# A change to a kernel

A Trainium2 kernel in raw Bass. Each change is traced through the code before it is run; then its result is given, and at the end why.

## The inputs

From the reference program:

~~~python
kernel_name = 'mk_gnn_preln_d2_gnn_r64_27f813'
~~~

The reference program's inputs, by name, type and shape:

~~~text
x: float32 [256, 1024]
src: int32 [8448]
dst: int32 [8448]
edge_weight: float32 [8448]
L0_gnn_W_hh: float32 [2048, 1024]
L0_gnn_b_hh: float32 [1024]
L0_gnn_W_oo: float32 [2048, 1024]
L0_gnn_b_oo: float32 [1024]
L0_gnn_W_ho: float32 [2048, 1024]
L0_gnn_b_ho: float32 [1024]
L0_gnn_W_a: float32 [1024, 1]
L0_gnn_b_a: float32 [1]
L0_gnn_W_hn: float32 [2048, 1024]
L0_gnn_b_hn: float32 [1024]
L0_gnn_W_on: float32 [2048, 1024]
L0_gnn_b_on: float32 [1024]
L1_gnn_bias: float32 [1024]
~~~

## The kernel

This version passes the check below. Parts that the changes do not touch are left out, as marked.

~~~python
import concourse.bass as bass
from concourse import mybir
from contextlib import ExitStack
P = 128
N = 256
NT = N // P
D = 1024
KC = D // P
HALF = 512
E = 8448
ET = E // P
NH = 64
# ... lines 13 to 40 left out
NP = 11
NQ = 8
RING = 9
WRING = 6
# ... lines 45 to 65 left out
ROW_SLOT = ROWS_AT % NP
HN_AT = ROWS_AT + NT
HN_IN_GP = 4
HN_SLOT = [(HN_AT + k) % NP for k in range(HN_IN_GP)]
BREP_AT = HN_AT + HN_IN_GP
BREP_SLOT = BREP_AT % NP
BIASES = 5
LOW0 = 32
NEG = -3.0e38
EPS = 1e-5
TAIL = (0, 1)
# ... lines 77 to 81 left out
Q_LAST = [max(i for i, place in enumerate(Q_PLACE) if place == p) for p in range(NQ + MORE_Q)]
FREED_Q = Q_LAST[1]
# ... lines 84 to 95 left out
def gnn_block(nc, x, edge_ids, edge_w, weights, bias_rows, w_a, b_a, l1_bias, out):
# ... lines 97 to 100 left out
    h_rows = nc.dram_tensor("h_rows", (N, D), f32, kind="Internal").ap()
    p_ho = nc.dram_tensor("p_ho", (N, D), f32, kind="Internal").ap()
    q_ho = nc.dram_tensor("q_ho", (N, D), f32, kind="Internal").ap()
    p_oo = nc.dram_tensor("p_oo", (N, D), f32, kind="Internal").ap()
    q_oo = nc.dram_tensor("q_oo", (N, D), f32, kind="Internal").ap()
    by_tile = lambda t: t.rearrange("(a p) d -> p a d", p=P)
    ctx = ExitStack()
    with ctx:
        sb = lambda name, shape, dt: ctx.enter_context(nc.sbuf_tensor(name, shape, dt))
        pb = lambda name, shape, dt: ctx.enter_context(nc.psum_tensor(name, shape, dt))
        sem = lambda name: ctx.enter_context(nc.semaphore(name))
        def shared(*makes):
            with ExitStack() as part:
                return [part.enter_context(nc.sbuf_tensor(*m)) for m in makes]
        _, hsT = shared(("t_low", [P, 2, NT, D], f32), ("hsT", [P, 2, KC, P], f32))
        x1, AT, Wd, h2, h2T = shared(("x1", [P, NT, D], f32), ("AT", [P, NT, N], f32), ("Wd", [P, NT, N], f32),
                                     ("h2", [P, NT, N], f32), ("h2T", [P, NT, N], f32))
        T = sb("T", [P, 3, NT, D], f32)
        W = sb("W", [P, WSLOTS, D], f32)
# ... lines 120 to 128 stand in the diff
        RL = sb("RL", [P, LRING, 2, N], f32r)
        xs, h = shared(("xs", [P, NT, D], f32), ("h", [P, NT, D], f32))
        _, hs = shared(("gp_low", [P, NP - 2, D], f32), ("hs", [P, 2, D], f32))
        Gp = sb("Gp", [P, NP, D], f32)
        top_w = [Gp[:, slot, :] for slot in LAST_SLOT]
        hn_pairs = [Gp[:, slot:slot + 2, :] for slot in HN_SLOT[::2]]
        hn_pairs += [W[:, s:s + 2, :] for s in [(TOPS + 2 * LAST_TOP + n) % WSLOTS for n in range(0, KC - HN_IN_GP, 2)]]
        hn_w = [pair[:, i, :] for pair in hn_pairs for i in range(2)]
        q_place = [Gq[:, n, :] for n in range(NQ)] + [T[:, n // 2, n % 2, :] for n in range(MORE_Q)]
        rows_h = Gp[:, ROW_SLOT:ROW_SLOT + NT, :]
        brep = Gp[:, BREP_SLOT, :]
        wa = sb("wa", [P, D], f32)
        biases = sb("biases", [LOW0 + 32, D], f32r)
# ... lines 142 to 146 left out
        selk = sb("selk", [LOW0 + 32, 3 * NH], f32r)
# ... lines 148 to 150 left out
        zero = sb("zero", [P, HALF], bf16)
        bar = sb("bar", [P, 1], f32)
        st = sb("st", [P, NT, 2, 6], f32)
        mv = sb("mv", [P, NT, 2], f32)
# ... lines 155 to 158 left out
        minus = sb("minus", [P, 1], f32)
        unit = sb("unit", [P, 1], f32)
        warm = sb("warm", [P, 1], f32)
        lg = sb("lg", [P, 2, LOT], f32)
        lgh = sb("lgh", [P, 2, LOT], f32r)
        lgl = sb("lgl", [P, 2, LOT], f32)
        ew = sb("ew", [P, ET], f32)
        brow, = shared(("brow", [LOW0 + 32, D], f32))
        few = sb("few", [P, 2, NT, N], f32)
        pre_f, = shared(("pre_f", [P, 3, D], f32))
# ... lines 169 to 177 stand in the diff
        A = sb("A", [P, NT, N], f32)
        den = sb("den", [P, NT], f32)
        pre_pairs = [pre_f[:, 1:3, :], pre_l[:, :, :]]
        pre_pairs += [Gq[:, HALVES + n:HALVES + n + 2, :] for n in range(0, PRE_GQ, 2)] + [T[:, 1, :, :]]
        pre = [pair[:, i, :] for pair in pre_pairs for i in range(2)]
        psG = pb("psG", [P, 4, HALF], f32)
        psB = pb("psB", [P, 2, HALF], f32)
        psA = pb("psA", [P, NT, N], f32)
        psW = pb("psW", [P, NT, N], f32)
        lower, upper = slice(0, NH), slice(NH, P)
        psC = psB[:, 0, :].rearrange("p (c n) -> p c n", n=N)
        psF = psB[:, 1, :].rearrange("p (c n) -> p c n", n=N)
        psS = psB[:, 0, N:N + 2 * 6]
        whole = lambda ps: ps[:, :, :].rearrange("p c n -> p (c n)")
        hT_banks = [psB[:, 0, :], psB[:, 1, :], whole(psA), whole(psW)]
        s_x = [[sem(f"x_in{t}{half}") for half in range(2)] for t in range(NT)]
        s_zero, s_hip, s_hd = sem("zero_made"), sem("first_w_high_made"), sem("h_last_half_made")
        s_ids, s_ew, s_wa, s_small = map(sem, ("ids_in", "ew_in", "wa_in", "small_in"))
        s_w0, s_w = sem("first_w_in"), [sem(f"w_in{i}") for i in range(WPAIRS)]
        s_pre = [sem(f"early_w_in{n}") for n in range(PRE // 2)]
        s_hi, s_lo, s_wused = sem("w_high_made"), sem("w_low_made"), sem("w_used")
        s_lb, s_const, s_eps, s_pool = sem("l1_bias_in"), sem("const_made"), sem("eps_made"), sem("pool_step")
        s_idf = sem("ids_as_float")
        s_hst, s_hg = sem("h_stored"), [sem("hsrc_in"), sem("hdst_in")]
        s_tab = [sem("p_ho_stored"), sem("q_ho_stored"), sem("p_oo_stored"), sem("q_oo_stored")]
        s_gp = [sem(f"p_rows{i}") for i in range(NP)]
        s_gq = [sem(f"q_rows{i}") for i in range(NQ + MORE_Q)]
        s_sum, s_used = sem("rows_added"), sem("rows_used")
        s_v = sem("vector_step")
        s_h, s_hT, s_hTc, s_hTl, s_hTf = sem("h_made"), sem("hT_made"), sem("hT_high"), sem("hT_low"), sem("hT_copied")
        s_hsT, s_hsTc = sem("hsT_made"), sem("hsT_copied")
        s_evac = sem("unit_copied")
        s_ewh, s_bh, s_bl = sem("weights_high"), sem("biases_high"), sem("biases_low")
        s_hhc = sem("first_kind_copied")
        s_hh, s_lgh, s_lgl = sem("hh_logit"), sem("logits_high"), sem("logits_low")
        s_ohs, s_ohd = sem("src_onehot"), sem("dst_onehot")
        s_wprod, s_lprod = sem("weight_products"), sem("logit_products")
        s_counted, s_placed = sem("edges_counted"), sem("logits_placed")
        s_few, s_Lfew = sem("few_counts_copied"), sem("few_logits_copied")
        s_ef, s_exf = sem("few_exp_in"), sem("few_exp_out")
# ... lines 218 to 224 stand in the diff
        s_var, s_sd, s_nb = sem("var1"), sem("std1"), sem("norm1")
        s_half, s_evd = sem("first_rows_ready"), sem("odd_banks_copied")
        s_cm, s_fewc = sem("counts_guarded"), sem("few_counted")
        s_hn, s_hr = [sem(f"hn_weights_in{j}") for j in range(KC // 2)], sem("rows_again")
        s_top = [sem(f"last_top_in{n}") for n in range(len(LAST_SLOT))]
        s_selk = sem("kinds_of_rows")
        s_zT, s_zTc, s_stp, s_sts = sem("sumsT_made"), sem("sumsT_copied"), sem("piece_stats"), sem("stats_moved")
# ... lines 232 to 234 left out
        def _(sp):
            for t in range(NT):
                for half in range(2):
                    cols = slice(half * HALF, (half + 1) * HALF)
                    sp.dma_start(xs[:, t, cols], by_tile(x)[:, t, cols]).then_inc(s_x[t][half], 16)
            def chunk_pair(j):
                return weights[j * P:(j + 1) * P, :].rearrange("p (i d) -> p i d", d=D)
# ... lines 242 to 257 left out
            sp.dma_start(bar[:, :], b_a.broadcast_to((P, 1))).then_inc(s_small, 16)
# ... lines 259 to 261 left out
            for j in range(WPAIRS, TOPS // 2 + LATE_TOP):
# ... lines 263 to 269 left out
                elif j == WPAIRS + 2:
                    load_pre(1)
                    sp.dma_start(wa[:, :], w_a.broadcast_to((P, D))).then_inc(s_wa, 16)
# ... lines 273 to 281 left out
            def load_last(n):
                sp.wait_ge(s_used, FREED + n + 1)
                sp.dma_start(top_w[n], chunk_pair((TOPS + PRE) // 2 + LAST_TOP + n // 2)[:, n % 2, :]
                             ).then_inc(s_top[n], 16)
            def load_hn(j):
                if 2 * j < HN_IN_GP:
                    sp.wait_ge(s_used, HN_AT + 2 * j + 2)
# ... lines 289 to 291 left out
            sp.wait_ge(s_sum, LATE_TILES)
            load_top(LATE_TOP)
            sp.wait_ge(s_sum, LAST_TILES)
            for n in range(len(LAST_SLOT)):
                load_last(n)
            sp.wait_ge(s_sum, HN_TILES)
            sp.wait_ge(s_hst, 16)
            sp.wait_ge(s_used, ROWS_AT + NT)
# ... lines 300 to 313 stand in the diff
                sp.dma_start(out[rows, HALF:D], x1[place_of, 0, HALF:D]).then_inc(s_out, 16)
            sp.wait_ge(s_ylo, 2)
            sp.dma_start(out[P:N, N:D], x1[:, 1, N:D]).then_inc(s_out, 16)
            for n, t in enumerate(TAIL):
                sp.wait_ge(s_o, n + 1)
                sp.dma_start(by_tile(out)[:, t, 0:N], x1[:, t, 0:N]).then_inc(s_out, 16)
            sp.wait_ge(s_out, 16 * (2 * NT + 2))
        @block.gpsimd
        def _(pool):
            nc.gpsimd.memset(epst[:, :], EPS).then_inc(s_eps, 1)
            nc.gpsimd.memset(zero[:, :], 0.0).then_inc(s_zero, 1)
            nc.gpsimd.memset(minus[:, :], -1.0)
            nc.gpsimd.memset(unit[:, :], 1.0)
# ... lines 327 to 349 left out
            def p_rows(i):
                if i >= NP:
                    pool.wait_ge(s_used, i - NP + 1)
# ... lines 353 to 363 left out
            def q_rows(i):
                if Q_TURN[i]:
                    pool.wait_ge(s_sum, max(j for j in range(i) if Q_PLACE[j] == Q_PLACE[i]) + 1)
# ... lines 367 to 389 left out
        def _(act):
            act.wait_ge(s_eps, 1)
            nc.scalar.activation(warm[:, :], epst[:, :], ACT.Sqrt)
            def spread(t):
                act.wait_ge(s_var, t + 1)
                nc.scalar.activation(sd[:, t:t + 1], mv[:, t, 1:2], ACT.Sqrt, bias=epst[:, 0:1]).then_inc(s_sd, 1)
            def h_half(t, half):
                act.wait_ge(s_nb, t + 1)
                cols = slice(half * HALF, (half + 1) * HALF)
                nc.scalar.activation(h[:, t, cols], xs[:, t, cols], ACT.Relu, bias=nb[:, t:t + 1],
                                     scale=rs[:, t:t + 1]).then_inc(s_h, 1)
# ... lines 401 to 405 left out
            def high(q):
# ... lines 407 to 409 left out
                nc.scalar.copy(Wh[:, q % HALVES, :], W[:, q % WSLOTS, :]).then_inc(s_hi, 1)
# ... lines 411 to 413 left out
            def evac_even(unit):
                if unit:
                    act.wait_ge(s_tab[0], 32)
                for t in range(NT):
                    if t == 0:
                        act.wait_ge(s_half, unit + 1)
                    else:
                        act.wait_ge(s_wused, (unit + 1) * KC)
                    nc.scalar.copy(T[:, 0, t, 0:HALF], psG[:, 2 * t, :]).then_inc(s_evac, 1)
                    act.wait_ge(s_evac, 2 * unit + t + 1)
                    act.wait_ge(s_evd, 2 * unit + t + 1)
                    act.dma_start(by_tile((p_ho, q_ho)[unit])[:, t, :], T[:, 0, t, :]).then_inc(s_tab[unit], 16)
            def evac(jobs, table):
                act.wait_ge(s_wused, jobs)
                for b in range(2 * NT):
                    nc.scalar.copy(T[:, table, b // 2, b % 2 * HALF:(b % 2 + 1) * HALF], psG[:, b, :]
                                   ).then_inc(s_evac, 1)
            def store(copied, table, dram, stored):
                act.wait_ge(s_evac, copied)
                act.dma_start(by_tile(dram), T[:, table, :, :]).then_inc(stored, 16)
            for b in range(4):
# ... lines 435 to 437 left out
                nc.scalar.copy(hTh[:, 2 * b:2 * b + 2, :], hT_banks[b].rearrange("p (k n) -> p k n", n=N)
                               ).then_inc(s_hTc, 1)
            highs(4, 6)
            for b in range(4):
                act.wait_ge(s_hTl, b + 1)
                nc.scalar.copy(hT[:, 2 * b:2 * b + 2, :], hT_banks[b].rearrange("p (k n) -> p k n", n=N)
                               ).then_inc(s_hTf, 1)
            act.wait_ge(s_ew, 16)
            nc.scalar.copy(ewh[:, :], ew[:, :]).then_inc(s_ewh, 1)
            act.wait_ge(s_small, 48)
# ... lines 448 to 453 stand in the diff
            for r in range(4):
                highs(KC + 4 + r, KC + 5 + r)
                act.wait_ge(s_hsT, r + 1)
                nc.scalar.copy(hsT[:, r // 2, 4 * (r % 2):4 * (r % 2) + 4, :],
                               psB[:, r % 2, :].rearrange("p (k e) -> p k e", e=P)).then_inc(s_hsTc, 1)
            evac_even(1)
            for n, row in enumerate((2, 3, 2)):
                nc.scalar.copy(selk[:, n * NH:(n + 1) * NH], sel[:, row:row + 1].broadcast_to((LOW0 + 32, NH))
                               ).then_inc(s_selk, 1)
            def weight_products(first, tiles):
                for i, t in enumerate(tiles):
# ... lines 465 to 468 left out
                    for half, val in enumerate((ewh, ewl)):
                        last = nc.scalar.activation(RW[:, w % WRING, half, :], ohs[:, (first + i) % RING, :].bitcast(f32),
                                                    ACT.Copy, scale=val[:, t:t + 1].bitcast(f32))
                    last.then_inc(s_wprod, 1)
            def logit_product(g, i, half, val):
# ... lines 474 to 478 left out
                return nc.scalar.activation(RL[:, n % LRING, half, :], ohs[:, (ENTRY[g] + i) % RING, :].bitcast(f32),
                                            ACT.Copy, scale=val[:, g % 2, i:i + 1])
            def logit_products(g):
                size, first = len(LOTS[g]), LTH[LOTS[g][0]]
                if LOTS[g][0]:
                    act.wait_ge(s_used, PLACE[LOTS[g][-1]] + 1)
                else:
                    act.wait_ge(s_hh, 1)
                nc.scalar.copy(lgh[:, g % 2, 0:size], lg[:, g % 2, 0:size]).then_inc(s_lgh, 1)
                logit_product(g, 0, 0, lg)
                act.wait_ge(s_lgh, g + 1)
                for i in range(size):
                    nc.scalar.activation(lgl[:, g % 2, i:i + 1], lgh[:, g % 2, i:i + 1].bitcast(f32), ACT.Identity,
                                         bias=lg[:, g % 2, i:i + 1], scale=-1.0).then_inc(s_lgl, 1)
                for i in range(size):
                    if i:
                        logit_product(g, i, 0, lg)
                    act.wait_ge(s_lgl, first + i + 1)
# ... lines 497 to 507 stand in the diff
            for kind, bank in enumerate((psF, psC)):
                act.wait_ge(s_fewc, kind + 1)
                nc.scalar.copy(few[:, kind, :, :], bank).then_inc(s_few, 1)
            weight_products(0, EARLY)
            lot_weights(0)
            done = 0
            for g in range(NLOTS):
# ... lines 515 to 521 left out
                if g == 1:
                    act.wait_ge(s_wused, SPLIT + HH)
                    for half in range(2):
                        nc.scalar.copy(T[:, 2, 0, half * HALF:(half + 1) * HALF], psG[:, half, :]).then_inc(s_hhc, 1)
                if g == HH_LOT or g == LAST_OO:
                    act.wait_ge(s_placed, LTH[LOTS[g][-1]] + 1)
                    nc.scalar.copy(L_few[:, g // LAST_OO, :, :], psF).then_inc(s_Lfew, 1)
                done += JOBS_IN[g]
                if g - LAST_OO == 1:
                    act.wait_ge(s_ef, 1)
                    for c in range(NT):
                        nc.scalar.activation(L_few[:, :, c, :], L_few[:, :, c, :], ACT.Exp, bias=nm[:, 0, c:c + 1]
                                             ).then_inc(s_exf, 1)
                if JOBS_IN[g] and done % KC == 0 and done < JOBS:
                    u = done // KC - 1
                    if u == 0:
                        act.wait_ge(s_tab[1], 32)
                    evac(SPLIT + HH + done, u)
                    if u < 2:
                        store(8 + 4 * u, u, (p_oo, q_oo)[u], s_tab[2 + u])
            act.wait_ge(s_tab[3], 16)
            act.wait_ge(s_counted, ET)
# ... lines 544 to 557 stand in the diff
            for n, t in enumerate(TAIL):
                act.wait_ge(s_nb2, n + 1)
                nc.scalar.activation(h2[:, t, :], x1[:, t, 0:N], ACT.Relu, bias=nb[:, t:t + 1],
                                     scale=rs[:, t:t + 1]).then_inc(s_h2, 1)
            for n, t in enumerate(TAIL):
                act.wait_ge(s_h2T, n + 1)
                nc.scalar.copy(h2T[:, :, t * P:(t + 1) * P], psB[:, t, 0:N].rearrange("p (j n) -> p j n", n=P)
                               ).then_inc(s_h2Tc, 1)
        @block.vector
        def _(dve):
            steps = [0]
            def mark(ins):
                steps[0] += 1
                ins.then_inc(s_v, 1)
                return steps[0]
            def chain(ins):
                dve.wait_ge(s_v, mark(ins))
            def half_stats(t, b):
                dve.wait_ge(s_x[t][b], 16)
                chain(nc.vector.bn_stats(st[:, t, b, :], xs[:, t, b * HALF:(b + 1) * HALF]))
            def variance(t):
                nc.vector.bn_aggr(mv[:, t, :], st[:, t, :, :].rearrange("p b s -> p (b s)")).then_inc(s_var, 1)
            def norm(t):
                dve.wait_ge(s_sd, t + 1)
                chain(nc.vector.reciprocal(rs[:, t:t + 1], sd[:, t:t + 1]))
                nc.vector.scalar_tensor_tensor(out=nb[:, t:t + 1], in0=mv[:, t, 0:1], scalar=-1.0, in1=rs[:, t:t + 1],
                                               op0=ALU.mult, op1=ALU.mult).then_inc(s_nb, 1)
# ... lines 585 to 594 left out
            nc.vector.tensor_scalar(h[:, 1, HALF:D], h[:, 1, HALF:D], 0.0, None, ALU.max).then_inc(s_hd, 1)
            def low(q):
# ... lines 597 to 600 left out
                nc.vector.tensor_tensor(Wl[:, q % HALVES, :], W[:, q % WSLOTS, :], Wh[:, q % HALVES, :].bitcast(f32),
                                        ALU.subtract).then_inc(s_lo, 1)
            def h_low(b):
                dve.wait_ge(s_hTc, b + 1)
                nc.vector.tensor_tensor(hTl[:, 2 * b:2 * b + 2, :], hT_banks[b].rearrange("p (k n) -> p k n", n=N),
                                        hTh[:, 2 * b:2 * b + 2, :].bitcast(f32), ALU.subtract).then_inc(s_hTl, 1)
# ... lines 607 to 611 left out
            dve.wait_ge(s_bh, 2)
            low_rows = slice(LOW0, LOW0 + 32)
            nc.vector.tensor_tensor(biases[low_rows, :], brow[low_rows, :], biases[low_rows, :].bitcast(f32),
                                    ALU.subtract).then_inc(s_bl, 1)
            def evac_odd(unit):
                if unit:
                    dve.wait_ge(s_tab[0], 32)
                for t in range(NT):
                    if t == 0:
                        dve.wait_ge(s_half, unit + 1)
                    else:
                        dve.wait_ge(s_wused, (unit + 1) * KC)
                    nc.vector.tensor_copy(T[:, 0, t, HALF:D], psG[:, 2 * t + 1, :]).then_inc(s_evd, 1)
# ... lines 625 to 643 left out
            def total(i):
                dve.wait_ge(s_gp[i % NP], 16 * (i // NP + 1))
                dve.wait_ge(s_gq[Q_PLACE[i]], 16 * (Q_TURN[i] + 1))
                nc.vector.tensor_tensor(Gp[:, i % NP, :], Gp[:, i % NP, :], q_place[Q_PLACE[i]], ALU.add).then_inc(s_sum, 1)
            def logit(i, col):
                dve.wait_ge(s_sum, i + 1)
                nc.vector.scalar_tensor_tensor(out=Gp[:, i % NP, :], in0=Gp[:, i % NP, :], scalar=0.0, in1=wa[:, :],
                                               op0=ALU.max, op1=ALU.mult, accum_out=col).then_inc(s_used, 1)
            def hh_logit(col):
                dve.wait_ge(s_hhc, 2)
                rows = T[:, 2, 0, :]
                nc.vector.scalar_tensor_tensor(out=rows, in0=rows, scalar=0.0, in1=wa[:, :], op0=ALU.max, op1=ALU.mult,
                                               accum_out=col).then_inc(s_hh, 1)
# ... lines 657 to 681 left out
            def few_inverse():
                dve.wait_ge(s_few, 2)
                chain(nc.vector.tensor_scalar(inv_few[:, :, :, :], few[:, :, :, :], 1.0, None, ALU.max))
                chain(nc.vector.reciprocal(inv_few[:, :, :, :], inv_few[:, :, :, :]))
            def few_offs(kind, c):
                dve.wait_ge(s_wused, SPLIT + HH)
                counts, off_of = few[:, kind, c, :], off_few[:, kind, c, :]
                chain(nc.vector.tensor_scalar(off_of, counts, 0.5, NEG, ALU.is_lt, ALU.mult))
                chain(nc.vector.tensor_scalar(off_of, off_of, bar[:, 0:1], None, ALU.add))
            def few_max():
                dve.wait_ge(s_Lfew, 2)
                chain(nc.vector.tensor_tensor(L_few[:, :, :, :], L_few[:, :, :, :], inv_few[:, :, :, :], ALU.mult))
                for c in range(NT):
                    last = mark(nc.vector.tensor_tensor_reduce(out=L_few[:, :, c, :], in0=L_few[:, :, c, :],
                                                               in1=off_few[:, :, c, :], scale=1.0, scalar=NEG, op0=ALU.add,
                                                               op1=ALU.max, accum_out=mx[:, 0, c:c + 1]))
                dve.wait_ge(s_v, last)
                nc.vector.tensor_scalar(nm[:, 0, :], mx[:, 0, :], -1.0, None, ALU.mult).then_inc(s_ef, 1)
# ... lines 700 to 706 stand in the diff
            evac_odd(1)
            few_inverse()
            lot_onehots(1, 0, LOT)
            lot_onehots(2, 0, 1)
            lot_start(0)
            for g in range(NLOTS):
                lot_logits(g)
                lot_start(g + 1)
                if 0 <= g - FEW_LOT < 2 * NT:
                    few_offs((g - FEW_LOT) // NT, (g - FEW_LOT) % NT)
                if g - LAST_OO == 1:
                    few_max()
                elif g - LAST_OO == 2:
                    few_sums()
            def inverse(c, c0, c1):
# ... lines 722 to 732 stand in the diff
                dve.wait_ge(s_fall, c + 1)
                chain(nc.vector.scalar_tensor_tensor(out=A[:, c, :], in0=A[:, c, :], scalar=fall[:, c:c + 1],
                                                     in1=Ex[:, c, :], op0=ALU.mult, op1=ALU.add,
                                                     accum_out=den[:, c:c + 1]))
                chain(nc.vector.tensor_scalar(den[:, c:c + 1], den[:, c:c + 1], 0.5, None, ALU.max))
# ... lines 738 to 755 stand in the diff
                chain(nc.vector.scalar_tensor_tensor(out=x1[:, t, cols], in0=psG[:, 2 * t + half, :], scalar=0.0,
                                                     in1=x1[:, t, cols], op0=ALU.max, op1=ALU.add))
            def rows_stats(t, half):
                return nc.vector.bn_stats(st[:, t, half, :], x1[:, t, half * HALF:(half + 1) * HALF])
            def norm2(n, t):
                dve.wait_ge(s_sd2, n + 1)
# ... lines 762 to 785 stand in the diff
            for _ in range(WARM):
                nc.tensor.matmul(psG[:, 0, :], zero[:, 0:P], zero[:, :], start=True, stop=True, skip_group_check=True)
            pe.wait_ge(s_const, 1)
            for t in range(NT):
                for b in range(4):
                    if t == NT - 1 and b == 2:
                        pe.wait_ge(s_hd, 1)
                    elif b % 2 == 0:
                        pe.wait_ge(s_h, 2 * t + b // 2 + 1)
                    for i in range(2):
                        k = 2 * b + i
                        last = nc.tensor.transpose(hT_banks[b][:, (2 * i + t) * P:(2 * i + t + 1) * P],
                                                   h[:, t, k * P:(k + 1) * P], ident[:, :])
                    if t == NT - 1:
                        last.then_inc(s_hT, 1)
            def clear(bank):
                nc.tensor.matmul(bank, zero[:, 0:P], zero[:, :], start=True, stop=False, skip_group_check=True)
            def free(bank, unit):
                if unit < 2:
                    pe.wait_ge(s_evd if bank % 2 else s_evac, 2 * unit + bank // 2 + 1)
                else:
                    pe.wait_ge(s_evac, 4 * unit - 4 + bank + 1)
            def bias(row, rows, bank, unit):
                for half in range(2):
                    free(bank + half, unit)
                    nc.tensor.matmul(psG[rows, bank + half, :],
                                     selr[:, row:row + 1].broadcast_to((LOW0 + 32, rows.stop - rows.start)),
                                     biases[:, half * HALF:(half + 1) * HALF], start=True, stop=False,
                                     skip_group_check=True)
            everyone = slice(0, P)
            def split_chunk(q, k, opened):
# ... lines 817 to 824 left out
                for t, n in order:
                    if q == KC and n == 0:
                        bias(0, everyone, 2 * t, 0)
                    cols = slice(t * P, (t + 1) * P)
# ... lines 829 to 833 left out
                    for half in range(2):
                        ins = nc.tensor.matmul(psG[:, 2 * t + half, :], lhs[:, k, cols],
# ... lines 836 to 838 left out
                    if k == KC - 1 and (t, n) == (0, 2):
                        ins.then_inc(s_half, 1)
                ins.then_inc(s_wused, 1)
# ... lines 842 to 848 left out
            pe.wait_ge(s_bh, 2)
            for k in range(KC):
                split_chunk(KC + k, k, True)
                r = k
                if r < 4:
# ... lines 854 to 857 left out
                    for q in range(4):
                        kk = 4 * (r % 2) + q
                        last = nc.tensor.transpose(psB[:, r % 2, q * P:(q + 1) * P],
                                                   hs[:, r // 2, kk * P:(kk + 1) * P], ident[:, :])
                    last.then_inc(s_hsT, 1)
            def chunk_in(q):
                pe.wait_ge(s_w[q // 2 % WPAIRS], 16 * (q // WSLOTS + 1))
            def place(maps, bank, slot):
                for c in range(NT):
                    for m in maps:
                        ins = nc.tensor.matmul(bank[:, c, :], ohd[:, slot, c * P:(c + 1) * P], m,
                                               start=False, stop=False, skip_group_check=True)
                return ins
            def count(first, tiles):
                for i, t in enumerate(tiles):
# ... lines 873 to 881 left out
                    place([RW[:, w % WRING, half, :] for half in range(2)], psW, slot).then_inc(s_counted, 1)
            def early_counts():
# ... lines 884 to 887 left out
                for n, t in enumerate(EARLY):
                    last = place([ohs[:, n % RING, :]], psF if t == 0 else psC, n % RING)
                    if t in (0, OO[-1]):
                        last.then_inc(s_fewc, 1)
# ... lines 892 to 910 left out
            for step, n in enumerate(HH_ORDER):
# ... lines 912 to 918 left out
                for half in range(2):
                    last = nc.tensor.matmul(psG[:, half, :], hsT[:, c, k, :], rows[:, half * HALF:(half + 1) * HALF],
                                            start=False, stop=step == HH - 1, skip_group_check=True)
                last.then_inc(s_wused, 1)
# ... lines 923 to 930 left out
            def job(j):
                u, k = divmod(j, KC)
                if u < 3:
# ... lines 934 to 943 left out
                    for t in range(NT):
                        for half in range(2):
                            if u > 1 and k == 0:
                                free(2 * t + half, 1 + u)
                            last = nc.tensor.matmul(psG[:, 2 * t + half, :], hT[:, k, t * P:(t + 1) * P],
                                                    W[:, s, half * HALF:(half + 1) * HALF],
                                                    start=u != 1 and k == 0, stop=k == KC - 1, skip_group_check=True)
                    last.then_inc(s_wused, 1)
                    return
                q = TOPS + 2 * k
                if k == 0:
                    bias(3, everyone, 2, 4)
                    pe.wait_ge(s_selk, 3)
                    for half in range(2):
                        free(half, 4)
                        nc.tensor.matmul(psG[:, half, :], selk[:, half * NH:half * NH + P],
                                         biases[:, half * HALF:(half + 1) * HALF], start=True, stop=False,
                                         skip_group_check=True)
# ... lines 962 to 975 left out
                for half in range(2):
                    cols = slice(half * HALF, (half + 1) * HALF)
                    nc.tensor.matmul(psG[(lower, upper)[half], half, :], hT[:, k, 0:NH], hn[:, cols],
                                     start=False, stop=False, skip_group_check=True)
                    last = nc.tensor.matmul(psG[(upper, lower)[half], half, :], hT[:, k, NH:P], on[:, cols],
                                            start=False, stop=False, skip_group_check=True)
                last.then_inc(s_wused, 1)
            pe.wait_ge(s_hTf, 4)
            jobs = iter(range(JOBS))
            for g in range(1, NLOTS):
                for _ in range(JOBS_IN[g]):
# ... lines 987 to 994 left out
            def keep_busy(spare, times):
                for _ in range(times):
                    nc.tensor.matmul(spare, ident[:, :], ident[:, :], start=True, stop=True,
                                     skip_group_check=True)
            def turned(c):
                pe.wait_ge(s_alpha, c + 1)
                for j in range(NT):
                    ins = nc.tensor.transpose(psB[:, 1, c * N + j * P:c * N + (j + 1) * P], A[:, c, j * P:(j + 1) * P],
                                              ident[:, :])
# ... lines 1004 to 1010 stand in the diff
                for j in range(NT):
                    ins = nc.tensor.matmul(psG[:, 2 + half, :], AT[:, j, P:N], T[:, 2, j, half * HALF:(half + 1) * HALF],
                                           start=False, stop=j == NT - 1, skip_group_check=True)
                ins.then_inc(s_up[1], 1)
            def hn_rows(half, k):
                return nc.tensor.matmul(psG[(lower, upper)[half], half, :], zT[:, k, :],
                                        hn_w[k][:, half * HALF:(half + 1) * HALF],
                                        start=False, stop=k == KC - 1, skip_group_check=True)
            def on_rows(half, j):
                return nc.tensor.matmul(psG[(upper, lower)[half], half, :], AT[:, j, NH:P],
                                        T[:, 2, j, half * HALF:(half + 1) * HALF],
                                        start=False, stop=j == NT - 1, skip_group_check=True)
            def swapped_stats():
                pe.wait_ge(s_stp, 2)
                nc.tensor.matmul(psS[:, 0:6], ident[:, :], st[:, 0, 0, :], start=True, stop=True, skip_group_check=True)
                nc.tensor.matmul(psS[lower, 6:12], ident[:, upper], st[:, 0, 1, :], start=True, stop=True,
                                 skip_group_check=True)
                nc.tensor.matmul(psS[upper, 6:12], ident[:, lower], st[:, 0, 1, :], start=True, stop=True,
                                 skip_group_check=True).then_inc(s_sts, 1)
            def h2_turned(n, t):
                pe.wait_ge(s_h2, n + 1)
                for j in range(NT):
                    ins = nc.tensor.transpose(psB[:, t, j * P:(j + 1) * P], h2[:, t, j * P:(j + 1) * P], ident[:, :])
                ins.then_inc(s_h2T, 1)
            def second_layer(n, t):
                pe.wait_ge(s_h2Tc, n + 1)
                for j in range(NT):
                    ins = nc.tensor.matmul((psW, psA)[t][:, 0, :], h2T[:, j, t * P:(t + 1) * P], Wd[:, j, :],
                                           start=False, stop=j == NT - 1, skip_group_check=True)
                ins.then_inc(s_y, 1)
            def second_bias(t):
# ... lines 1042 to 1062 stand in the diff
                    on_rows(1, i - KC)
# ... lines 1064 to 1080 stand in the diff
    from concourse.bass_utils import run_bass_kernel_spmd
    a = {k: np.asarray(v) for k, v in inputs.items()}
    D_ = 1024
    top = lambda w: a[f"L0_gnn_W_{w}"][:D_]
    bot = lambda w: a[f"L0_gnn_W_{w}"][D_:]
    cols = lambda v: v.reshape(-1, 128).T
    both = np.stack([top("on").reshape(-1, 128, D_), top("hn").reshape(-1, 128, D_)], axis=1).reshape(-1, D_)
    arrays = {
        "x": a["x"],
        "edge_ids": np.ascontiguousarray(np.stack([cols(a["src"]), cols(a["dst"])], axis=2)),
        "edge_w": np.ascontiguousarray(cols(a["edge_weight"])),
# ... lines 1092 to 1097 left out
        "l1_bias": a["L1_gnn_bias"].reshape(1, -1),
# ... lines 1099 to 1104 left out
~~~

## The check

Each version is built for the chip and then run in the instruction-level simulator with its race detector on. The run must end, and the outputs must be finite and agree with the reference within bounds. A version can fail by a data race, a semaphore race, a deadlock, NaN or inf, wrong values, a read of memory that it has not written, or a refusal by the build. The simulator fills memory that was never written with NaN and refuses most reads of bytes that still belong to an earlier tile.

## Change 1, to the kernel above

~~~diff
--- before.py
+++ after.py
@@ -120,9 +120,7 @@
         hT = sb("hT", [P, KC, N], f32)
         Wh, Wl, hTh, hTl = shared(("Wh", [P, HALVES, D], f32r), ("Wl", [P, HALVES, D], f32r),
                                   ("hTh", [P, KC, N], f32r), ("hTl", [P, KC, N], f32r))
-        _, inv, off, Z, Ex, zT = shared(("gq_low", [P, 1, D], f32), ("inv", [P, NT, N], f32),
-                                           ("off", [P, NT, N], f32), ("Z", [P, NT, N], f32), ("Ex", [P, NT, N], f32),
-                                           ("zT", [P, KC, NH], f32))
+        _, zT = shared(("gq_low", [P, 1, D], f32), ("zT", [P, KC, NH], f32))
         Gq = sb("Gq", [P, NQ, D], f32)
         RW = sb("RW", [P, WRING, 2, N], f32r)
         _, pre_l = shared(("rl_low", [P, D], f32), ("pre_l", [P, 2, D], f32))
@@ -169,9 +167,11 @@
         inv_few = sb("inv_few", [P, 2, NT, N], f32)
         L_few = sb("L_few", [P, 2, NT, N], f32)
         off_few = sb("off_few", [P, 2, NT, N], f32)
+        inv, off = few[:, 0, :, :], few[:, 1, :, :]
+        Z, Ex = inv_few[:, 0, :, :], inv_few[:, 1, :, :]
+        nbar = sb("nbar", [P, 1], f32)
         mx = sb("mx", [P, 2, NT], f32)
         nm = sb("nm", [P, 2, NT], f32)
-        ed = sb("ed", [P, NT], f32)
         fall = sb("fall", [P, NT], f32)
         ohd = sb("ohd", [P, RING, N], f32r)
         ohs = sb("ohs", [P, RING, N], f32r)
@@ -218,7 +218,8 @@
         s_ed, s_ex, s_fall = sem("exp_in"), sem("exp_out"), sem("max_fall_out")
         s_ATd = sem("AT_copied_second")
         s_alpha = sem("A_over_den")
-        s_xlo, s_ylo = sem("x_again"), sem("tail_columns_ready")
+        s_xlo, s_xhi, s_ylo = sem("x_again0"), sem("x_again1"), sem("tail_columns_ready")
+        s_fewsum = sem("few_sums_made")
         s_AT, s_ATc, s_up = sem("AT_made"), sem("AT_copied"), [sem("update_made0"), sem("update_made1")]
         s_Wd, s_st2, s_sd2, s_nb2, s_h2 = sem("Wd_copied"), sem("var2"), sem("std2"), sem("norm2"), sem("h2_made")
         s_h2T, s_h2Tc, s_y, s_o, s_out = sem("h2T_made"), sem("h2T_copied"), sem("y_made"), sem("out_ready"), sem("out_stored")
@@ -300,14 +301,14 @@
             sp.dma_start(rows_h, by_tile(h_rows)).then_inc(s_hr, 16)
             for j in range(KC // 2):
                 load_hn(j)
-            sp.wait_ge(s_used, BREP_AT + 1)
-            sp.dma_start(brep, l1_bias.broadcast_to((P, D))).then_inc(s_lb, 16)
             sp.wait_ge(s_tab[2], 16)
             sp.wait_ge(s_sum, len(GATHERED))
-            sp.dma_start(x1[:, 1, :], x[P:N, :]).then_inc(s_xlo, 16)
             sp.dma_start(x1[:, 0, 0:HALF], x[0:P, 0:HALF]).then_inc(s_xlo, 16)
             for rows, place_of in ((lower, upper), (upper, lower)):
                 sp.dma_start(x1[place_of, 0, HALF:D], x[rows, HALF:D]).then_inc(s_xlo, 16)
+            sp.dma_start(x1[:, 1, :], x[P:N, :]).then_inc(s_xhi, 16)
+            sp.wait_ge(s_used, BREP_AT + 1)
+            sp.dma_start(brep, l1_bias.broadcast_to((P, D))).then_inc(s_lb, 16)
             sp.wait_ge(s_ylo, 1)
             sp.dma_start(out[0:P, N:HALF], x1[:, 0, N:HALF]).then_inc(s_out, 16)
             for rows, place_of in ((lower, upper), (upper, lower)):
@@ -448,6 +449,7 @@
             nc.scalar.copy(biases[:, :], brow[:, :]).then_inc(s_bh, 1)
             act.wait_ge(s_const, 1)
             nc.scalar.copy(selr[:, :], sel[:, :]).then_inc(s_bh, 1)
+            nc.scalar.activation(nbar[:, :], bar[:, :], ACT.Copy, scale=-1.0).then_inc(s_bh, 1)
             highs(6, KC + 2)
             evac_even(0)
             highs(KC + 2, KC + 4)
@@ -497,11 +499,13 @@
                     logit_product(g, i, 1, lgl).then_inc(s_lprod, 1)
             def guard_counts():
                 act.wait_ge(s_counted, ET)
-                act.wait_ge(s_sum, FREED_Q + 1)
-                nc.scalar.activation(inv[:, :, :], psC, ACT.Relu, bias=minus[:, 0:1]).then_inc(s_cm, 1)
-                nc.scalar.activation(off[:, :, :], psC, ACT.Relu, bias=unit[:, 0:1], scale=-1.0).then_inc(s_cm, 1)
+                act.wait_ge(s_fewsum, 1)
+                act.wait_ge(s_bh, 3)
+                nc.scalar.activation(inv, psC, ACT.Relu, bias=minus[:, 0:1]).then_inc(s_cm, 1)
+                nc.scalar.activation(off, psC, ACT.Relu, bias=unit[:, 0:1], scale=-1.0).then_inc(s_cm, 1)
                 act.wait_ge(s_cm, 2)
-                nc.scalar.activation(off[:, :, :], off[:, :, :], ACT.Identity, bias=bar[:, 0:1], scale=NEG).then_inc(s_cm, 1)
+                nc.scalar.activation(inv, inv, ACT.Identity, bias=minus[:, 0:1], scale=-1.0).then_inc(s_cm, 1)
+                nc.scalar.activation(off, off, ACT.Identity, bias=nbar[:, 0:1], scale=-NEG).then_inc(s_cm, 1)
             def lot_weights(g):
                 if LOTS[g][0] > OO_TILES:
                     weight_products(ENTRY[g], LOTS[g])
@@ -544,14 +548,16 @@
             nc.scalar.copy(Wd[:, :, :], psW[:, :, :]).then_inc(s_Wd, 1)
             for c in range(NT):
                 act.wait_ge(s_ed, c + 1)
-                nc.scalar.activation(Ex[:, c, :], Z[:, c, :], ACT.Exp, bias=nm[:, 1, c:c + 1]).then_inc(s_ex, 1)
-                nc.scalar.activation(fall[:, c:c + 1], ed[:, c:c + 1], ACT.Exp).then_inc(s_fall, 1)
+                nc.scalar.activation(Ex[:, c, :], Z[:, c, :], ACT.Exp, bias=nm[:, 1, c:c + 1], scale=-1.0).then_inc(s_ex, 1)
+                nc.scalar.activation(fall[:, c:c + 1], nm[:, 1, c:c + 1], ACT.Exp, bias=mx[:, 0, c:c + 1]).then_inc(s_fall, 1)
                 if c == 0:
                     act.wait_ge(s_AT, 1)
                     nc.scalar.copy(AT[:, :, 0:P], psB[:, 1, 0:N].rearrange("p (j n) -> p j n", n=P)).then_inc(s_ATc, 1)
+            for part in range(2):
+                act.wait_ge(s_zT, part + 1)
+                nc.scalar.copy(zT[:, 4 * part:4 * part + 4, :],
+                               (psW[:, 0, :], psB[:, 1, 0:N])[part].rearrange("p (k n) -> p k n", n=NH)).then_inc(s_zTc, 1)
             nc.scalar.activation(warm[:, :], epst[:, :], ACT.Sqrt)
-            act.wait_ge(s_zT, 1)
-            nc.scalar.copy(zT[:, :, :], whole(psW).rearrange("p (k n) -> p k n", n=NH)).then_inc(s_zTc, 1)
             for n, t in enumerate(TAIL):
                 act.wait_ge(s_st2, n + 1)
                 nc.scalar.activation(sd[:, t:t + 1], mv[:, t, 1:2], ACT.Sqrt, bias=epst[:, 0:1]).then_inc(s_sd2, 1)
@@ -700,7 +706,7 @@
             def few_sums():
                 dve.wait_ge(s_exf, NT)
                 chain(nc.vector.tensor_tensor(L_few[:, :, :, :], L_few[:, :, :, :], few[:, :, :, :], ALU.mult))
-                chain(nc.vector.tensor_tensor(A[:, :, :], L_few[:, 0, :, :], L_few[:, 1, :, :], ALU.add))
+                nc.vector.tensor_tensor(A[:, :, :], L_few[:, 0, :, :], L_few[:, 1, :, :], ALU.add).then_inc(s_fewsum, 1)
             for n, t in enumerate(EARLY):
                 onehot(n, t)
             lot_onehots(0, 0, LOT)
@@ -722,11 +728,9 @@
                 chain(nc.vector.reciprocal(inv[:, c, c0:c1], inv[:, c, c0:c1]))
             def exp_in(c):
                 chain(nc.vector.tensor_tensor(Z[:, c, :], psA[:, c, :], inv[:, c, :], ALU.mult))
-                chain(nc.vector.tensor_tensor_reduce(out=Z[:, c, :], in0=Z[:, c, :], in1=off[:, c, :], scale=1.0,
-                                                     scalar=mx[:, 0, c:c + 1], op0=ALU.add, op1=ALU.max,
-                                                     accum_out=mx[:, 1, c:c + 1]))
-                nc.vector.tensor_scalar(nm[:, 1, c:c + 1], mx[:, 1, c:c + 1], -1.0, None, ALU.mult)
-                nc.vector.tensor_tensor(ed[:, c:c + 1], mx[:, 0, c:c + 1], mx[:, 1, c:c + 1], ALU.subtract).then_inc(s_ed, 1)
+                nc.vector.tensor_tensor_reduce(out=Z[:, c, :], in0=Z[:, c, :], in1=off[:, c, :], scale=1.0,
+                                                     scalar=nm[:, 0, c:c + 1], op0=ALU.add, op1=ALU.min,
+                                                     accum_out=nm[:, 1, c:c + 1]).then_inc(s_ed, 1)
             def alphas(c):
                 dve.wait_ge(s_ex, c + 1)
                 chain(nc.vector.tensor_tensor(Ex[:, c, :], Ex[:, c, :], psC[:, c, :], ALU.mult))
@@ -738,18 +742,20 @@
                 chain(nc.vector.reciprocal(den[:, c:c + 1], den[:, c:c + 1]))
                 nc.vector.tensor_scalar(A[:, c, :], A[:, c, :], den[:, c:c + 1], None, ALU.mult).then_inc(s_alpha, 1)
             dve.wait_ge(s_cm, 3)
-            chain(nc.vector.tensor_scalar(inv[:, :, :], inv[:, :, :], 1.0, None, ALU.add))
+            dve.wait_ge(s_ef, 1)
+            dve.wait_ge(s_fewsum, 1)
             inverse(0, 0, N)
+            inverse(1, 0, NH)
+            dve.wait_ge(s_cm, 4)
             dve.wait_ge(s_placed, ET)
             exp_in(0)
-            inverse(1, 0, P)
+            inverse(1, NH, P)
             alphas(0)
             inverse(1, P, N)
             exp_in(1)
             alphas(1)
             dve.wait_ge(s_AT, 2)
             nc.vector.tensor_copy(AT[:, :, P:N], psB[:, 1, N:2 * N].rearrange("p (j n) -> p j n", n=P)).then_inc(s_ATd, 1)
-            dve.wait_ge(s_xlo, 16 * 4)
             def new_rows(t, half):
                 cols = slice(half * HALF, (half + 1) * HALF)
                 dve.wait_ge(s_up[t], half + 1)
@@ -762,24 +768,28 @@
                 chain(nc.vector.reciprocal(rs[:, t:t + 1], sd[:, t:t + 1]))
                 nc.vector.scalar_tensor_tensor(out=nb[:, t:t + 1], in0=mv[:, t, 0:1], scalar=-1.0,
                                                in1=rs[:, t:t + 1], op0=ALU.mult, op1=ALU.mult).then_inc(s_nb2, 1)
-            new_rows(1, 0)
-            chain(rows_stats(1, 0))
+            dve.wait_ge(s_xlo, 16 * 3)
             for half in range(2):
                 new_rows(0, half)
                 rows_stats(0, half).then_inc(s_stp, 1)
-            new_rows(1, 1)
+            dve.wait_ge(s_xhi, 16)
+            new_rows(1, 0)
+            rows_stats(1, 0)
             dve.wait_ge(s_sts, 1)
             nc.vector.bn_aggr(mv[:, 0, :], psS).then_inc(s_st2, 1)
+            norm2(0, 0)
+            new_rows(1, 1)
             chain(rows_stats(1, 1))
             nc.vector.bn_aggr(mv[:, 1, :], st[:, 1, :, :].rearrange("p b s -> p (b s)")).then_inc(s_st2, 1)
-            for n, t in enumerate(TAIL):
-                norm2(n, t)
+            norm2(1, 1)
+            def second_rows(n, t):
+                dve.wait_ge(s_y, n + 1)
+                nc.vector.tensor_tensor(x1[:, t, 0:N], x1[:, t, 0:N], (psW, psA)[t][:, 0, :], ALU.add).then_inc(s_o, 1)
+            second_rows(0, 0)
             dve.wait_ge(s_lb, 16)
             for t in TAIL:
                 nc.vector.tensor_tensor(x1[:, t, N:D], x1[:, t, N:D], brep[:, N:D], ALU.add).then_inc(s_ylo, 1)
-            for n, t in enumerate(TAIL):
-                dve.wait_ge(s_y, n + 1)
-                nc.vector.tensor_tensor(x1[:, t, 0:N], x1[:, t, 0:N], (psW, psA)[t][:, 0, :], ALU.add).then_inc(s_o, 1)
+            second_rows(1, 1)
         @block.tensor
         def _(pe):
             pe.wait_ge(s_zero, 1)
@@ -1004,7 +1014,7 @@
                 ins.then_inc(s_AT, 1)
             def sums(k):
                 for j in range(NT):
-                    ins = nc.tensor.matmul(whole(psW)[:, k * NH:(k + 1) * NH], rows_h[:, j, k * P:(k + 1) * P],
+                    ins = nc.tensor.matmul((psW[:, 0, :], psB[:, 1, 0:N])[k // 4][:, k % 4 * NH:(k % 4 + 1) * NH], rows_h[:, j, k * P:(k + 1) * P],
                                            AT[:, j, 0:NH], start=j == 0, stop=j == NT - 1, skip_group_check=True)
                 return ins
             def far_rows(half):
@@ -1042,21 +1052,18 @@
                 nc.tensor.matmul((psW, psA)[t][:, 0, :], unit[0:1, 0:1].broadcast_to((1, P)), brep[0:1, 0:N],
                                  start=True, stop=False, skip_group_check=True)
             pe.wait_ge(s_Wd, 1)
-            keep_busy(psW[:, 0, 0:P], 2)
             turned(0)
             keep_busy(psW[:, 0, 0:P], 2)
             pe.wait_ge(s_ATc, 1)
             pe.wait_ge(s_evac, 16)
             pe.wait_ge(s_hr, 16)
-            for k in range(KC - 1):
-                sums(k)
-            turned(1)
-            sums(KC - 1).then_inc(s_zT, 1)
-            pe.wait_ge(s_ATd, 1)
-            far_rows(0)
-            pe.wait_ge(s_zTc, 1)
+            for k in range(KC):
+                last = sums(k)
+                if k % 4 == 3:
+                    last.then_inc(s_zT, 1)
             for i in range(KC + NT):
                 if i < KC:
+                    pe.wait_ge(s_zTc, i // 4 + 1)
                     pe.wait_ge(s_hn[i // 2], 16)
                     last = hn_rows(0, i)
                 else:
@@ -1064,17 +1071,22 @@
                 if i == KC - 1:
                     last.then_inc(s_up[0], 1)
                 last = on_rows(0, i) if i < NT else hn_rows(1, i - NT)
+                if i == 4:
+                    turned(1)
             last.then_inc(s_up[0], 1)
+            pe.wait_ge(s_ATd, 1)
+            far_rows(0)
+            swapped_stats()
             far_rows(1)
-            swapped_stats()
             pe.wait_ge(s_lb, 16)
             for t in TAIL:
                 second_bias(t)
+            h2_turned(0, 0)
+            keep_busy(psB[:, 1, N:N + P], 2)
+            second_layer(0, 0)
             keep_busy(psB[:, 1, N:N + P], 5)
-            for n, t in enumerate(TAIL):
-                h2_turned(n, t)
-            for n, t in enumerate(TAIL):
-                second_layer(n, t)
+            h2_turned(1, 1)
+            second_layer(1, 1)
 def kernel(**inputs):
     import numpy as np
     import concourse.bacc as bacc
~~~

### Trace

1. Hunks in order.
- a. `inv, off, Z, Ex` leave the `shared` group; `zT` keeps its offset behind `gq_low`.
- b. `inv, off` become views of `few`, `Z, Ex` views of `inv_few`; `nbar` is new, `ed` goes.
- c. `s_xhi`, `s_fewsum` are new.
- d. SP: `x1[:, 1, :]` moves to `s_xhi`; the `brep` load moves after the x loads.
- e. ScalarE: `nbar = -bar`, third increment of `s_bh`.
- f. `guard_counts`: new waits, four `s_cm` increments, signs flipped.
- g. ScalarE tail: Exp with `scale=-1.0`; `zT` copied in two parts from `psW[:, 0, :]` and `psB[:, 1, 0:N]`.
- h. `few_sums` increments `s_fewsum`.
- i. `exp_in` reduces with min into `nm[:, 1]`.
- j. VectorE: waits on `s_cm` 3 and 4, inverse split at NH.
- k. VectorE tail reordered; `rows_stats(1, 0)` loses its `chain`.
- l. `sums(k)` writes psW bank for k<4, psB bank 1 for k≥4.
- m. TensorE tail: `s_zT` twice, `turned(1)` at i == 4, `far_rows`, `swapped_stats` and second layer reordered.

2. Arithmetic (f, g, i). With count c: `inv = -Relu(c-1) - 1 = -max(c,1)`, its reciprocal is negative, so Z = −(mean logit). `off = Relu(1-c)·3e38 - bar`, the negation of the old `off`. The min seeded with `nm[:,0] = -mx0` gives `nm1 = -max(mx0, max Z_old)`. `Exp(-Z + nm1)` equals the old `Exp(Z_old - mx1)`; `fall = Exp(nm1 + mx0)` equals `Exp(ed)`. For c = 0 the argument is about −3e38, finite, and Exp gives 0. Values agree.

3. `s_bh` (e). Increments come from ScalarE in the order biases, selr, nbar; the Trainium skill, "PSUM — Partial Sum Buffer", states that ScalarE's and VectorE's queues are strict FIFO. Waits at 2 are still met by the first two. `bar` is loaded under `act.wait_ge(s_small, 48)` before the copy, and `act.wait_ge(s_bh, 3)` orders `nbar` before its use as bias.

4. Aliases (b, f, h). Does the write of `inv`/`off` overrun readers of `few`? The last reader is the chained multiply in `few_sums`, followed by the add that raises `s_fewsum`; `few_offs` reads are chained earlier. `act.wait_ge(s_fewsum, 1)` closes it. `Z`, `Ex` overwrite `inv_few`, last read by the chained first line of `few_max`; Z is written later on VectorE, Ex after `s_ed`. `A` is read in `alphas` after `dve.wait_ge(s_fewsum, 1)`. `dve.wait_ge(s_ef, 1)` covers the `nm[:, 0]` scalar. The call site of `guard_counts` is in lines left out; `s_fewsum` needs `s_exf`, raised at g = LAST_OO+1, and the position relative to it cannot be checked. The dropped `act.wait_ge(s_sum, FREED_Q + 1)` guarded the Gq bytes; `zT` still lies there, and its copy follows `s_zT`, behind `s_hr`, behind SP's `s_sum` wait at HN_TILES, whose value is left out.

5. `s_cm` (f, j). Order: 1 inv, 2 off, wait 2, 3 inv negated, 4 off scaled. `inverse` runs after 3, `exp_in(0)` after 4. Inverses cover c=1 columns 0:64, 64:128, 128:256, each once.

6. psB bank 1 on TensorE (l, m). N = 256 fp32, so `psB[:, 1, 0:N]` and `psB[:, 1, N:2N]` are halves of one 2 KiB bank.
- `turned(0)` writes columns 0:256; ScalarE copies them to AT and raises `s_ATc`; `pe.wait_ge(s_ATc, 1)` precedes `sums`.
- k = 0..3 write psW columns 0, 64, 128, 192; `s_zT` = 1. k = 4..7 write psB bank 1 columns 0..255; `s_zT` = 2. AT[:, j, 0:NH] as moving operand gives 64 columns on 128 partitions; each group of two matmuls finishes before the next `start`, so only bits are cleared.
- ScalarE part 0 reads psW while k = 4..7 write psB bank 1: different banks. Part 1 reads psB bank 1 after `s_zT` ≥ 2 and raises `s_zTc` to 2.
- Loop: i = 0..3 wait `s_zTc` ≥ 1, `hn_rows(0, i)` uses zT[k<4], `hn_rows(1, i-2)` uses k = 0, 1. At i = 4 the wait is `4 // 4 + 1` = 2. Does `turned(1)` write the bank while ScalarE reads it? It stands after that wait in the same trip, so `s_zTc` ≥ 2 closes it. i = 7 uses k = 7 and 5; i = 9 ends with `hn_rows(1, 7)`.
- VectorE reads columns 256:512 after `s_AT` ≥ 2; trips 5..9 write psG only. `keep_busy(psB[:, 1, N:N + P])` comes after `pe.wait_ge(s_ATd, 1)`.
- psC is psB bank 0, so `alphas(1)` does not meet these writes. Earlier psF reads end under `s_Lfew`, which `few_max` waits for before `alphas`.

7. psW. `pe.wait_ge(s_Wd, 1)` stays before `keep_busy` and `sums`. `second_bias(0)` overwrites `psW[:, 0, :]` after `s_zTc` ≥ 1.

8. Deadlock. ScalarE: c=0 Exp, AT copy, wait `s_ed` 2, then `s_zT`. `exp_in(1)` follows `alphas(0)` and needs nothing from TensorE. `turned(1)` needs `alphas(1)`, which needs the c=1 Exps, issued before the zT copies. VectorE then waits `s_AT` 2, `s_up[0]` 1, 2, raises `s_stp` 2, waits `s_up[1]` 1 (`far_rows(0)`), `s_sts`, then `s_up[1]` 2; TensorE gives them in that order. ScalarE runs both Sqrt, both h2, both h2T copies; `s_nb2` 2 comes before `second_rows(0, 0)`, so `s_y` 1 has no cycle. On SP the `brep` wait on `s_used` is met in the lot loop.

9. x loads (d, k). `s_xlo` gets three DMAs, wait 48 is the full count; `s_xhi` 16 precedes `new_rows(1, 0)`.

10. Bank 0 and bank 1 in the tail. `swapped_stats` writes psS in bank 0 after `s_stp` 2, past `alphas(1)`. `h2_turned(0, 0)` writes bank 0 after `s_h2` 1, which follows `bn_aggr` of psS. ScalarE reads bank 0 while `keep_busy` writes bank 1. `h2_turned(1, 1)` follows both `keep_busy` calls; the bank 1 copy waits `s_h2T` 2. `second_rows(0, 0)` reads psW while `second_layer(1, 1)` writes psA. `second_layer(0, 0)` reads only `h2T[:, j, 0:P]`, copied under `s_h2Tc` 1.

11. Unchained `rows_stats(1, 0)` (k). It writes `st[:, 1, 0, :]`, read by the last `bn_aggr`. The Trainium skill, "VectorE: DVE Perf Modes", warns that a same-engine read-after-write needs a semaphore or an intervening op. Between them stand chained ops in `norm2(0, 0)` and `new_rows(1, 1)`, and `chain(rows_stats(1, 1))`; on the FIFO queue their completion waits cover the earlier write. It raises no semaphore, so `s_stp` stays 2. TensorE reads `st[:, 0]` only. `x1` columns 0:N and N:D stay disjoint; `s_o` and `s_ylo` counts are unchanged.

12. Weighing. No printed line gives a certain fault. The riskiest new access is `turned(1)` writing the bank that ScalarE reads for zT part 1, closed by `pe.wait_ge(s_zTc, i // 4 + 1)` at i = 4. Next come the unchained `rows_stats(1, 0)` and the unseen call site of `guard_counts`. The forecast is a pass.

Verdict before the run: it passes the check (chance of passing: 77 in 100).

### Result

The version passed the check. It also gave the right result on a Trainium2 chip.

## Why change 1 passed

A near version failed with a data race:

~~~text
PsumBankConflict: PSUM bank conflict (core 0): Activation READ(psW) and the earlier PE WRITE(psW) both use PSUM bank 7, partitions 0-31, and nothing orders them: the earlier instruction is PE instruction #1119 and engine Activation is only synchronized with PE instructions through #1111.
Prior Instruction I-3862 :  PE Matmult out=[dt.float32@psW_set+448:[[512, 128], [1, 64]]] in=[dt.float32@AT_set+256:[[512, 128], [1, 64]], dt.float32@Gp_set+4992:[[11264, 128], [1, 128]]] start_tensor_calc=False stop_tensor_calc=True tile_size=(128, 128) tile_position=(0, 0)  update:S[sumsT_made]++1
[cut]
~~~

From that version to this one (the hunks that bear on the fault; 4 others are left out):

~~~diff
--- before.py
+++ after.py
@@ -557,6 +556,6 @@
             for part in range(2):
                 act.wait_ge(s_zT, part + 1)
-                nc.scalar.copy(zT[:, 4 * part:4 * part + 4, :], psW[:, part, :].rearrange("p (k n) -> p k n", n=NH)
-                               ).then_inc(s_zTc, 1)
+                nc.scalar.copy(zT[:, 4 * part:4 * part + 4, :],
+                               (psW[:, 0, :], psB[:, 1, 0:N])[part].rearrange("p (k n) -> p k n", n=NH)).then_inc(s_zTc, 1)
             nc.scalar.activation(warm[:, :], epst[:, :], ACT.Sqrt)
             for n, t in enumerate(TAIL):
@@ -1018,11 +1015,11 @@
             def sums(k):
                 for j in range(NT):
-                    ins = nc.tensor.matmul(whole(psW)[:, k * NH:(k + 1) * NH], rows_h[:, j, k * P:(k + 1) * P],
+                    ins = nc.tensor.matmul((psW[:, 0, :], psB[:, 1, 0:N])[k // 4][:, k % 4 * NH:(k % 4 + 1) * NH], rows_h[:, j, k * P:(k + 1) * P],
                                            AT[:, j, 0:NH], start=j == 0, stop=j == NT - 1, skip_group_check=True)
                 return ins
-            def far_rows(c0, c1):
+            def far_rows(half):
                 for j in range(NT):
-                    ins = nc.tensor.matmul(psG[:, 2 + c0 // HALF, c0 % HALF:(c1 - 1) % HALF + 1], AT[:, j, P:N],
-                                           T[:, 2, j, c0:c1], start=False, stop=j == NT - 1, skip_group_check=True)
+                    ins = nc.tensor.matmul(psG[:, 2 + half, :], AT[:, j, P:N], T[:, 2, j, half * HALF:(half + 1) * HALF],
+                                           start=False, stop=j == NT - 1, skip_group_check=True)
                 ins.then_inc(s_up[1], 1)
             def hn_rows(half, k):
~~~

The split `zT` copy lets ScalarE read the first four sums while TensorE still makes the last four. The deciding rule comes from the Trainium skill, "PSUM — Partial Sum Buffer": two engines on one bank and quadrant collide even at disjoint columns. `psW` is 2 × 256 fp32 per partition, exactly one 2 KiB bank.

The near version kept all eight sums in `whole(psW)[:, k * NH:(k + 1) * NH]`. Its message shows the write at `psW_set+448`, which is k = 7 (7 × 64), in bank 7. ScalarE was synchronized only through #1111, eight PE instructions before #1119, which matches k = 4..7 with two matmuls each. The reader is the part 0 copy, released at `s_zT` = 1: the part 1 copy waits for `s_zT` = 2, which the reported matmul itself raises (`update:S[sumsT_made]++1`). The kernel before the change also used `whole(psW)`, but it raised `s_zT` once, on `sums(KC - 1)`, and copied afterwards.

This version selects `(psW[:, 0, :], psB[:, 1, 0:N])[k // 4]`, so k = 4..7 land in another bank. Two of that bank's other uses stand next to the sums and their copy. `pe.wait_ge(s_ATc, 1)` ends the `AT` copy before the sums overwrite it. `pe.wait_ge(s_zTc, i // 4 + 1)` reaches 2 at i = 4, before `turned(1)` writes columns 256:512; an earlier `turned(1)` with this layout was not run.

The trace in hindsight. The forecast was right. Step 6 decided it: the part 0 copy and k = 4..7 use different banks, and `s_zTc` ≥ 2 precedes `turned(1)`.

Step 1a is false: "`zT` keeps its offset behind `gq_low`". With `inv, off, Z, Ex` (4 × 2048 B) gone, `zT` moves from byte 12288 to 4096 of the group, from `Gq` slot 3 to slot 1, the slot that the dropped wait on `FREED_Q = Q_LAST[1]` guarded.

Step 4 rested on left-out lines: the value of `HN_TILES` and the call site of `guard_counts`. The pass settles both for this build: no race on the `Gq` bytes and no deadlock over `s_fewsum`.

To carry over. When one PSUM evacuation is split so that a part is read while matmuls continue, check that the part being read and the part being written lie in different banks or quadrants, not merely different columns. Then check every other user of the newly borrowed bank: the new writes need a wait that covers its earlier readers, and its later users need a wait that covers that copy.
